# A change to a kernel

A Trainium2 kernel in raw Bass. Each change is traced through the code before it is run; then its result is given, and at the end why.

## The inputs

From the reference program:

~~~python
kernel_name = 'mk_decoder_preln_d1_seqx_r4_a8ff14'
~~~

The reference program's inputs, by name, type and shape:

~~~text
x: float32 [8, 512, 256]
ctx_1024: float32 [8, 512, 256]
L0_attn_Wqkv: float32 [256, 768]
L0_attn_bqkv: float32 [768]
L0_attn_Wln: float32 [256, 256]
L0_attn_bln: float32 [256]
L0_xattn_Wq: float32 [1024, 256]
L0_xattn_bq: float32 [1024]
L0_xattn_Wk: float32 [1024, 256]
L0_xattn_bk: float32 [1024]
L0_xattn_Wv: float32 [1024, 256]
L0_xattn_bv: float32 [1024]
L0_xattn_Wo: float32 [256, 1024]
L0_xattn_bo: float32 [256]
L0_ffn_router_w: float32 [256, 16]
L0_ffn_router_b: float32 [16]
L0_ffn_w1: float32 [16, 256, 512]
L0_ffn_b1: float32 [16, 512]
L0_ffn_w2: float32 [16, 512, 256]
L0_ffn_b2: float32 [16, 256]
~~~

## The kernel

This version passes the check below. Parts that the changes do not touch are left out, as marked.

~~~python
from contextlib import ExitStack
import numpy as np
import concourse.bass as bass
from concourse import mybir
F32 = mybir.dt.float32
F32R = mybir.dt.float32r
BF16 = mybir.dt.bfloat16
I32 = mybir.dt.int32
ACT = mybir.ActivationFunctionType
ALU = mybir.AluOpType
AX = mybir.AxisListType
P = 128
B, S, D = 8, 512, 256
N_TILES = S // P
KC = D // P
# ... lines 16 to 23 left out
RT = ROWS // P
# ... lines 25 to 33 left out
ID, GATE = D, D + 1
# ... lines 35 to 38 left out
NY, NT = 3, 5
ADD_STEP = 16 * RT
ADDS_FROM = 16 * N_TILES * TOPK * ((B - 1) // NY)
LN_EPS, EPS_SUM, EPS_NORM = 1e-5, 1e-7, 1e-12
# ... lines 43 to 53 left out
    def of(self, event):
        assert self.order[self.given] == event, (self.sem, self.order[self.given], event)
        self.given += 1
        return self.sem
class Waits:
    def __init__(self, engine):
        self.engine, self.passed = engine, {}
    def wait_ge(self, signal, event, when=True):
        if when and self.passed.get(id(signal), 0) < signal.value[event]:
            self.engine.wait_ge(signal.sem, signal.value[event])
            self.passed[id(signal)] = signal.value[event]
class Phase:
    def __init__(self, nc, stack, sems, name):
        self.nc, self.stack, self.sems, self.name = nc, stack, sems, name
    def sb(self, name, shape, dtype=F32):
        return self.stack.enter_context(self.nc.sbuf_tensor(f"{self.name}_{name}", shape, dtype))
    def bank(self, name):
# ... lines 71 to 79 left out
        sb = lambda name, shape, dtype=F32: stack.enter_context(nc.sbuf_tensor(f"ahead_{name}", shape, dtype))
# ... lines 81 to 83 left out
        self.bqT, self.bkT, self.bvT = (sb(name, [P, PAIRS]) for name in ("bqT", "bkT", "bvT"))
# ... lines 85 to 94 left out
        sb = lambda name, shape, dtype=F32: stack.enter_context(nc.sbuf_tensor(f"kept_{name}", shape, dtype))
        self.xn3 = sb("xn3", [P, N_TILES, PAY])
        self.rows_i = [sb(f"rows{i}", [P, N_TILES, TOPK], I32) for i in range(2)]
        self.x_in = [sb(f"x{i}", [P, RT, PAY]) for i in range(2)]
# ... lines 99 to 103 left out
class Tables:
# ... lines 105 to 113 left out
    def count_tiles(self, dve, w, done, part, kept, count):
        one, tiles, cum = (self.scr[:, i, :] for i in range(3))
        mult, add, sub = ALU.mult, ALU.add, ALU.subtract
# ... lines 117 to 130 left out
        for at, (first, n) in LATE_W2:
# ... lines 132 to 141 left out
    def find_owners(self, dve, w, done, part, number, kept):
        one, tiles, cum, hit = (self.scr[:, i, :] for i in range(4))
        owner, before, row, some, meets_1, meets_2, used = (self.of_tile[:, i:i + 1] for i in range(7))
        mult, add, sub = ALU.mult, ALU.add, ALU.subtract
# ... lines 146 to 151 left out
        dve.tensor_reduce(before, tiles, AX.X, add).then_inc(done.of("before"), 1)
# ... lines 153 to 162 left out
    def find_rows(self, dve, w, done, part, number, kept, count, ahead=None):
        cum = self.scr[:, 2, :]
        owner, before, row, some, meets_1, meets_2, used = (self.of_tile[:, i:i + 1] for i in range(7))
        mult, add, sub = ALU.mult, ALU.add, ALU.subtract
# ... lines 167 to 201 left out
            dve.tensor_tensor(kept.used[:, 1:E], cum[:, 1:E], cum[:, 0:E - 1], op=sub).then_inc(done.of("part"), 1)
# ... lines 203 to 207 left out
    def give_out(self, dve, done, part, bank, ahead, routing):
# ... lines 209 to 211 left out
        for back in (1, 2):
            skip = back if part == 0 else 0
            dve.tensor_tensor(routing["landed"][back - 1][:, first + skip:first + n], bank[0:1, (1 + back) * P + skip:(1 + back) * P + n],
                              ahead.landed_before[:, first + skip - back:first + n - back], op=ALU.add
                              ).then_inc(done.of(("landed", back)), 1)
def split3(a, b):
    (ah, al), (bh, bl) = a, b
    return ((al, bh), (ah, bl), (ah, bh))
def f32(ap):
    return ap.bitcast(F32)
def row_of(vector, n):
    return vector.rearrange("(a n) -> a n", a=1).broadcast_to([P, n])
def over_tiles(row, tiles):
    return row.rearrange("p (a c) -> p a c", a=1).broadcast_to([P, tiles, row.shape[1]])
def over_columns(ap, n):
    return ap.rearrange("p (t a) -> p t a", a=1).broadcast_to([P, ap.shape[1], n])
def first_attention(nc, sems, d, x1_dram, W, ahead, routing):
    with ExitStack() as stack:
        p = Phase(nc, stack, sems, "a1")
        sb, signal, landed = p.sb, p.counts, p.landed
        cols = lambda name, n=D: sb(name, [P, N_TILES, n])
        pair = lambda name, shape: tuple(sb(f"{name}_{part}", shape, F32R) for part in ("hi", "lo"))
        x1_both = sb("x1_both", [P, 2, N_TILES * D])
# ... lines 235 to 255 stand in the diff
        sq_q, sq_k, sq4 = [cols(f"sq_q{i}") for i in range(2)], cols("sq_k"), sb("sq4", [P, D])
        s2 = [sb(f"s2_{i}", [P, N_TILES, 2]) for i in range(2)]
        s4, qf = [sb(f"s4_{i}", [P, N_TILES]) for i in range(2)], sb("qf", [P, N_TILES])
        k2, k4, k2s = cols("k2"), cols("k4"), pair("k2s", [P, N_TILES, D])
        knorm, k4_rows = sb("knorm", [P, KC]), sb("k4_rows", [P, 2, D])
        T = [p.bank(f"T{i}") for i in range(2)]
        work = [p.bank(f"work{i}") for i in range(4)]
        KV, NB = p.bank("KV"), p.bank("NB")
        chunks = [(name, c) for name in W for c in range(KC)]
        batches, inputs = list(range(B)), list(range(B + 1))
        halves = [(b, u) for b in batches for u in range(2)]
        tiles = [(b, t) for b in batches for t in range(N_TILES)]
# ... lines 268 to 274 stand in the diff
        const = signal("const", ["zero", "ident"])
        ones_set = signal("ones_set", ["zeros_qk", "ones_qk", "power", "ones", "half"])
# ... lines 277 to 285 stand in the diff
        xT_pe, xT_hi, xT_lo = (signal(n, in_blocks) for n in ("xT_pe", "xT_hi", "xT_lo"))
        work_pe, work_ev = signal("work_pe", turns), signal("work_ev", [key for key in turns if key[0] != "qk"])
        v_hi, v_lo, xb_ev = (signal(n, halves) for n in ("v_hi", "v_lo", "xb_ev"))
        squared = signal("squared", [(b, t, part) for b, t in tiles for part in ("k", "q", "q4")])
        s2_eps, s2_inv, k2_ev = (signal(n, halves) for n in ("s2_eps", "s2_inv", "k2_ev"))
# ... lines 291 to 299 stand in the diff
        chunk_hi, chunk_lo = signal("chunk_hi", range(len(chunks))), signal("chunk_lo", range(len(chunks)))
        x1_back, ctx_in, ctx_hi, ctx_lo = landed("x1_back", [0]), landed("ctx_in", [0]), signal("ctx_hi", [0]), signal("ctx_lo", [0])
        small_in = landed("small_in", ["bqT", "bkT", "bvT", "bo", "rw", "rb"])
# ... lines 303 to 305 left out
        x_of = lambda b: x_in[b % 3] if b < B else ahead.x1_0
        chunk_of = lambda b: b - 1 if 1 <= b <= len(chunks) else None
        def sync(sp):
            w = Waits(sp)
            load = lambda b: sp.dma_start(x_in[b % 3][:], d['x'][b].rearrange("(t p) c -> p t c", p=P)
                                          ).then_inc(x_loaded[b % 3].of(b), 16)
# ... lines 312 to 318 stand in the diff
            load(1)
            w.wait_ge(b2_zero, 0)
            for i, at in enumerate(GATE_AT):
                sp.dma_start(b2[at:at + E], d['b2']).then_inc(b2_in.of(i), 16)
            for name, tile in (("bq", ahead.bqT), ("bk", ahead.bkT), ("bv", ahead.bvT)):
                sp.dma_start(tile[:], d[name].rearrange("(k p) -> p k", p=P), allow_slow_non_contiguous=True
                             ).then_inc(small_in.of(name + "T"), 16)
            sp.dma_start(ahead.bo, row_of(d['bo'], D)).then_inc(small_in.of("bo"), 16)
            sp.dma_start(ahead.rw[:], rows('router_w')).then_inc(small_in.of("rw"), 16)
            sp.dma_start(ahead.rb[:], row_of(d['router_b'], E)).then_inc(small_in.of("rb"), 16)
            for b in range(B + 1):
                k = chunk_of(b)
                if k is not None:
                    name, c = chunks[k]
                    w.wait_ge(w_lo, "wvT")
                    w.wait_ge(chunk_lo, k - 1, k >= 1)
                    sp.dma_start(chunk_in, d[name][c * P:(c + 1) * P, :]).then_inc(chunk_loaded.of(k), 16)
                if b == len(chunks) + 1:
                    w.wait_ge(chunk_lo, len(chunks) - 1)
                    sp.dma_start(ahead.ctx32[:], rows_of_ctx(0)).then_inc(ctx_in.of(0), 16)
# ... lines 339 to 347 left out
        def tensor(pe, project_early):
            w = Waits(pe)
            def turn(key):
                i = turn_at[key]
                before = turns[i - 4] if i >= 4 else None
                if before is not None and before[0] == "qk":
                    w.wait_ge(squared, (*before[1:], "q"))
                elif before is not None:
                    w.wait_ge(work_ev, before)
                return bank_of(key)
            def transpose_x(b):
                w.wait_ge(x_norm, b)
                for c in range(KC):
                    w.wait_ge(sqT_hi, (b - 2, c), b >= 2)
                    w.wait_ge(sqT_lo, (b - 2, c), b >= 2)
                    w.wait_ge(xT_lo, (b - 1, c), b == 1)
                    for t in range(N_TILES):
                        m = pe.transpose(T[c][:, t * P:(t + 1) * P], xn[:, t, c * P:(c + 1) * P], ident[:])
                    m.then_inc(xT_pe.of((b, c)), 1)
            def combine_weights():
                w.wait_ge(w_lo, "wvT")
                for c in range(KC):
                    for k in range(KC):
                        for i, (a, ww) in enumerate(split3(WvT, Wln)):
                            m = pe.matmul(KV[:, c * D:(c + 1) * D], a[:, k, c * P:(c + 1) * P], ww[:, k, :],
                                          start=(k == 0 and i == 0), stop=(k == KC - 1 and i == 2))
                m.then_inc(vl_pe.of("weight"), 1)
                w.wait_ge(w_lo, "bvB")
                for k in range(KC):
                    for i, (a, ww) in enumerate(split3(bvB, Wln)):
# ... lines 378 to 411 stand in the diff
                        w.wait_ge(xT_hi, (b, c))
                        w.wait_ge(xT_lo, (b, c))
                        for t in range(N_TILES):
                            m = pe.transpose(T[c][:, t * P:(t + 1) * P], sq_q[done % 2][:, t, c * P:(c + 1) * P], ident[:])
                        m.then_inc(sqT_pe.of((done, c)), 1)
# ... lines 417 to 464 stand in the diff
                    w.wait_ge(kvl_hi, (done, KC - 1))
                    w.wait_ge(kvl_lo, (done, KC - 1))
                    for u in range(2):
                        bank = turn(("y", done, u))
                        for t in (2 * u, 2 * u + 1):
                            for c in range(KC):
                                for i, (a, ww) in enumerate(split3(sqT, kvl)):
                                    m = pe.matmul(bank[:, (t % 2) * D:(t % 2 + 1) * D], a[:, c, t * P:(t + 1) * P],
                                                  ww[:, c, :], start=(c == 0 and i == 0),
                                                  stop=(c == KC - 1 and i == 2))
                        m.then_inc(work_pe.of(("y", done, u)), 1)
# ... lines 476 to 482 stand in the diff
            def square(b, u):
                w.wait_ge(sqT_pe, (b - 2, KC - 1), b >= 2)
                w.wait_ge(qf_ev, b - 2, b >= 2)
                w.wait_ge(k2_ev, (b - 1, u), b >= 1)
                for t in (2 * u, 2 * u + 1):
                    w.wait_ge(work_pe, ("qk", b, t))
                    act.activation(sq_k[:, t, :], bank_of(("qk", b, t))[:, D:512], ACT.Square, accum_out=s2[b % 2][:, t, 1:2]
                                   ).then_inc(squared.of((b, t, "k")), 1)
                    act.activation(sq_q[b % 2][:, t, :], bank_of(("qk", b, t))[:, 0:D], ACT.Square, accum_out=s2[b % 2][:, t, 0:1]
                                   ).then_inc(squared.of((b, t, "q")), 1)
                    w.wait_ge(squared, (b, t, "q"))
                    act.activation(sq4[:], sq_q[b % 2][:, t, :], ACT.Square, accum_out=s4[b % 2][:, t:t + 1]
# ... lines 495 to 503 stand in the diff
                w.wait_ge(kv_pe, b - 1, b >= 1)
                act.activation(k2s[0][:, ts, :], k2[:, ts, :], ACT.Copy).then_inc(k2_hi.of((b, u)), 1)
            def fourth(b, u):
                ts = slice(2 * u, 2 * u + 2)
# ... lines 508 to 514 stand in the diff
            act.activation(warm[:], power[:], ACT.Identity)
            w.wait_ge(wqkv_in, "in")
            w.wait_ge(w_mean_of, "neg")
# ... lines 518 to 525 stand in the diff
            act.activation(WvT[0][:], wvT32, ACT.Copy).then_inc(w_hi.of("wvT"), 1)
            w.wait_ge(bvT_in, "in")
            act.activation(bvB[0], over_columns(bvT[:], P), ACT.Copy).then_inc(w_hi.of("bvB"), 1)
            transpose_x(0)
            for b in range(B + 1):
# ... lines 531 to 537 stand in the diff
                    split_v(b, 0)
                if done >= 0:
                    w.wait_ge(work_pe, ("y", done - 1, 1) if done >= 1 else None, done >= 1)
# ... lines 541 to 549 stand in the diff
                if k is not None:
                    name, c = chunks[k]
                    w.wait_ge(chunk_loaded, k)
                    w.wait_ge(chunk_scaled, k, name == "WqT")
                    act.activation(W[name][0][:, c, :], chunk_in, ACT.Copy).then_inc(chunk_hi.of(k), 1)
                if b == len(chunks) + 1:
                    w.wait_ge(ctx_in, 0)
                    act.activation(ahead.cT0[0][:], ahead.ctx32[:], ACT.Copy).then_inc(ctx_hi.of(0), 1)
                if b < B:
# ... lines 559 to 567 stand in the diff
                    transpose_x(b + 1)
                if b < B:
                    split_v(b, 1)
                    split_k(b, 1)
                    fourth(b, 1)
        def vector(dve):
            w = Waits(dve)
            sub, add, mult = ALU.subtract, ALU.add, ALU.mult
# ... lines 576 to 587 left out
            def normalise(b):
                w.wait_ge(x_rstd, b)
                w.wait_ge(xT_pe, (b - 1, KC - 1), b >= 1)
                for t in range(N_TILES):
# ... lines 592 to 609 stand in the diff
                w.wait_ge(squared, (b, 2 * u + 1, "q4"))
                dve.tensor_scalar(inv[:, ts, :], inv[:, ts, :], EPS_SUM, None, add).then_inc(s2_eps.of((b, u)), 1)
                w.wait_ge(s2_eps, (b, u))
                dve.reciprocal(inv[:, ts, :], inv[:, ts, :]).then_inc(s2_inv.of((b, u)), 1)
# ... lines 614 to 620 left out
            def add_fourth(b):
                w.wait_ge(k4_ev, (b, 1))
                w.wait_ge(nb_pe, b - 1, b >= 1)
                dve.tensor_tensor(k4_rows[:], k4[:, 0:2, :], k4[:, 2:4, :], op=add).then_inc(k4_sum.of(b), 1)
            def split_k(b, u):
                ts = slice(2 * u, 2 * u + 2)
                w.wait_ge(kv_pe, b - 1, b >= 1)
                w.wait_ge(k2_hi, (b, u))
                dve.tensor_tensor(k2s[1][:, ts, :], k2[:, ts, :], f32(k2s[0][:, ts, :]), op=sub).then_inc(k2_lo.of((b, u)), 1)
# ... lines 630 to 667 left out
            def center_bias():
                hi_row, lo_row = slice(0, 1), slice(HD // 2, HD // 2 + 1)
                w.wait_ge(bqkv_in, "in")
                dve.tensor_reduce(b_mean[:], bias[:, 0:512].rearrange("p (j n) -> p j n", j=2), AX.X, add
                                  ).then_inc(b_mean_of.of("sum"), 1)
                w.wait_ge(b_mean_of, "sum")
                dve.tensor_scalar(b_mean[:], b_mean[:], -1.0 / D, None, mult).then_inc(b_mean_of.of("neg"), 1)
                w.wait_ge(b_mean_of, "neg")
                for j in range(2):
                    i = dve.tensor_scalar(bias[:, j * D:(j + 1) * D], bias[:, j * D:(j + 1) * D], b_mean[:, j:j + 1], None, add)
                i.then_inc(b_mean_of.of("centered"), 1)
                w.wait_ge(b_mean_of, "centered")
                w.wait_ge(ones_set, "ones_qk")
                dve.tensor_copy(bias_qk[hi_row, :], bias[hi_row, 0:512]).then_inc(b_mean_of.of("hi"), 1)
                dve.tensor_copy(bias_qk[lo_row, :], bias[lo_row, 0:512]).then_inc(b_mean_of.of("again"), 1)
                w.wait_ge(b_mean_of, "again")
                dve.tensor_tensor(bias_qk[lo_row, :], bias[lo_row, 0:512], f32(bias_qk[lo_row, :]), op=sub
                                  ).then_inc(b_mean_of.of("lo"), 1)
                dve.tensor_copy(ones_r[:], ones_qk[:]).then_inc(b_mean_of.of("ones"), 1)
            center_bias()
            find_mean(0)
            w.wait_ge(wqkv_in, "in")
            dve.tensor_reduce(w_mean[:], stage[:, :, 0:512].rearrange("p k (j n) -> p k j n", j=2), AX.X, add
                              ).then_inc(w_mean_of.of("sum"), 1)
            w.wait_ge(w_mean_of, "sum")
# ... lines 693 to 706 stand in the diff
            w.wait_ge(w_hi, "wvT")
            dve.tensor_tensor(WvT[1][:], wvT32, f32(WvT[0][:]), op=sub).then_inc(w_lo.of("wvT"), 1)
            w.wait_ge(w_hi, "bvB")
            dve.tensor_tensor(bvB[1], over_columns(bvT[:], P), f32(bvB[0]), op=sub).then_inc(w_lo.of("bvB"), 1)
            find_mean(1)
            for b in range(B + 1):
                done = b - 1
                if done >= 0:
                    add_fourth(done)
# ... lines 716 to 729 stand in the diff
                    get_b2_ready()
                if b == 2:
# ... lines 732 to 736 left out
                if done >= 0:
                    w.wait_ge(work_pe, ("y", done - 1, 1) if done >= 1 else None, done >= 1)
                    for c in range(KC):
                        w.wait_ge(sqT_hi, (done, c))
                        dve.tensor_tensor(sqT[1][:, c, :], T[c][:], f32(sqT[0][:, c, :]), op=sub).then_inc(sqT_lo.of((done, c)), 1)
                if b < B:
# ... lines 743 to 763 stand in the diff
                        w.wait_ge(kvl_hi, (done, c))
# ... lines 765 to 771 stand in the diff
                    take_y(done, 0)
# ... lines 773 to 776 left out
        def gpsimd(pool):
# ... lines 778 to 781 left out
            def add_x(b, u):
# ... lines 783 to 794 stand in the diff
                               pattern=[[-1, P]], channel_multiplier=1).then_inc(const.of("ident"), 1)
            pool.memset(f32(bias_qk[:]), 0.0).then_inc(ones_set.of("zeros_qk"), 1)
            pool.memset(ones_qk[:], 1.0).then_inc(ones_set.of("ones_qk"), 1)
            pool.memset(power[:], -0.5).then_inc(ones_set.of("power"), 1)
            pool.memset(ones[:], 1.0).then_inc(ones_set.of("ones"), 1)
# ... lines 800 to 820 left out
                pool.memset(ahead.sentinel[:, :, i_:i_ + 1], float(-1 - i_))
# ... lines 822 to 827 stand in the diff
                    add_x(b, 0)
                if 1 <= b < B:
                    find_mean(b + 1)
                if done >= 0:
                    w.wait_ge(kn_max, done)
                    pool.tensor_tensor(knorm[:], knorm[:], power[:, 0:KC], op=ALU.pow).then_inc(kn_inv.of(done), 1)
                k = chunk_of(b)
                if k is not None:
# ... lines 836 to 838 left out
                    pool.tensor_tensor(lo, chunk_in, f32(hi), op=ALU.subtract).then_inc(chunk_lo.of(k), 1)
                if b == len(chunks) + 1:
                    w.wait_ge(ctx_hi, 0)
                    pool.tensor_tensor(ahead.cT0[1][:], ahead.ctx32[:], f32(ahead.cT0[0][:]), op=ALU.subtract).then_inc(ctx_lo.of(0), 1)
                if b == B:
                    w.wait_ge(x_norm, B)
                    w.wait_ge(small_in, "rb")
                    pool.tensor_tensor(ahead.x1_0[:], ahead.x1_0[:], over_tiles(ahead.bo, N_TILES), op=ALU.add).then_inc(bo_added.of(0), 1)
                if b < B:
# ... lines 848 to 853 stand in the diff
ROWS_OF = {3: (3,), 2: (2,), 1: (1, 0)}
PROB_AT = {3: 0, 2: 512, 1: 896, 0: 1152}
# ... lines 856 to 859 left out
TURNS = (((0, (0,)),), ((0, (1, 3)),), ((1, (0,)),), ((1, (1, 3)),), ((0, (2,)), (1, (2,))))
# ... lines 861 to 864 left out
OF_LOAD = {e_: i for i, (first, last) in enumerate(LOAD_W2) for e_ in range(first, last)}
# ... lines 866 to 880 left out
def attention_plan():
    plan = [("begin", None), ("project_k", 0), ("project_v", (0, 0)), ("project_q", 0), ("project_v", (0, 1))]
    high_w2, low_w2 = ((lambda *mine, step=step: [(step, e_) for e_ in mine]) for step in ("high_w2", "low_w2"))
    for n in range(B * PAIRS + 1):
        b, p = divmod(n, PAIRS)
        done, coming = b - 1, b + 1
        turns = [("turn", (n - 1, i)) for i in range(len(TURNS))] if n >= 1 else []
# ... lines 888 to 939 left out
        for step, at in steps:
# ... lines 941 to 946 left out
def cross_attention(nc, sems, spent, d, x1_dram, x1_stored, out, rows_dram, routing, W, projecting, ahead, kept, hold, plan):
    with ExitStack() as stack:
        p = Phase(nc, stack, sems, "xa")
        sb, signal, landed = p.sb, p.counts, p.landed
# ... lines 951 to 953 left out
        cols = lambda n: sb(n, [P, N_TILES, D])
        ident, xn, ctx32, power = ahead.ident, ahead.xn, ahead.ctx32, ahead.power
        bqT, bkT, bvT, bo, rw, rb = ahead.bqT, ahead.bkT, ahead.bvT, ahead.bo, ahead.rw, ahead.rb
# ... lines 957 to 964 left out
        xT = ahead.xT0
# ... lines 966 to 982 left out
        own = lambda name, shape, dtype=F32: heads.enter_context(nc.sbuf_tensor(f"xa_{name}", shape, dtype))
# ... lines 984 to 998 left out
        batches = list(range(B))
        coming = batches[1:]
        blocks, coming_blocks = ([(b, c) for b in bs for c in range(KC)] for bs in (batches, coming))
# ... lines 1002 to 1006 left out
        turns = [(n, i) for n in pairs for i in range(len(TURNS))]
# ... lines 1008 to 1044 left out
        bank_of, turn = {}, 0
        freed_by, alone_after, last_alone = [], {}, (s_exp, (B * PAIRS - 1, 1, 1))
        for step, at in plan:
# ... lines 1048 to 1057 left out
        def bank(step, at):
# ... lines 1059 to 1061 left out
        def sync(sp, w, step, at):
# ... lines 1063 to 1074 left out
            elif step == "fill":
                part, e_ = at
# ... lines 1077 to 1079 left out
                rows = rows_dram[first:last, :].rearrange("(n p a) c -> p n a c", p=P, a=RT)
# ... lines 1081 to 1096 left out
        def tensor(pe, w, step, at):
# ... lines 1098 to 1164 left out
            elif step == "turn":
                n, turn = at
# ... lines 1167 to 1176 left out
            elif step == "weigh":
                pair = at
# ... lines 1179 to 1249 left out
        def scalar(act, w, step, at):
# ... lines 1251 to 1276 left out
            elif step == "soften":
# ... lines 1278 to 1282 left out
                for odd in range(2):
                    for i in ROWS_OF[blk]:
                        col, width = SCORE_COL[i], (i + 1) * P
                        m = act.activation(prob[n % 2][:, odd, PROB_AT[i]:PROB_AT[i] + width],
                                           SB[slot[at]][:, odd, col:col + width], ACT.Exp,
                                           bias=nmax[n % 2][:, i, odd:odd + 1], accum_out=sums[n % 2][:, i, odd:odd + 1])
                    m.then_inc(s_exp.of((n, blk, odd)), 1)
            elif step == "turn":
                n, turn = at
# ... lines 1292 to 1351 left out
        def vector(dve, w, step, at):
# ... lines 1353 to 1411 left out
            elif step == "even":
# ... lines 1413 to 1417 left out
                for odd in range(2):
                    for i in ROWS_OF[blk]:
                        part = prob[n % 2][:, odd, PROB_AT[i]:PROB_AT[i] + (i + 1) * P]
                        m = dve.tensor_scalar(part, part, sums[n % 2][:, i, odd:odd + 1], None, ALU.mult)
                m.then_inc(s_norm.of(at), 1)
            elif step == "output":
                b, g, u = at
                ts, x = slice(2 * u, 2 * u + 2), x1[b % 2]
# ... lines 1426 to 1460 left out
                dve.tensor_reduce(red[:], pr, AX.X, ALU.add).then_inc(r_dve.of((b, "sum")), 1)
# ... lines 1462 to 1493 left out
                dve.tensor_tensor(gate, pr, over_columns(red[:], E), op=ALU.mult).then_inc(r_dve.of((b, "weight")), 1)
# ... lines 1495 to 1512 left out
            elif step == "add_b2":
                b, u = at
                ts = slice(2 * u, 2 * u + 2)
# ... lines 1516 to 1553 left out
        def gpsimd(pool, w, step, at):
# ... lines 1555 to 1586 left out
            elif step == "scatter":
                b, part, n, blk = at
# ... lines 1589 to 1601 left out
CHAIN_AT, CHAIN_END = 6, 15
LATE_ROOM = 552
def experts(nc, sems, d, rows_dram, out, routing, held, ahead, kept, gone):
    with ExitStack() as stack:
        p = Phase(nc, stack, sems, "ex")
        sb, signal, landed = p.sb, p.counts, p.landed
# ... lines 1608 to 1621 left out
        x_in = [*kept.x_in, *(xn3[:].rearrange("p (i a) c -> p i a c", a=RT)[:, i] for i in range(2))]
        w1, xT = [w1_of(0), w1_1], [xT_of(0), xT1]
        y.append(y_of(2))
        XB = [p.bank(f"X{i}") for i in range(2)]
        HB = [p.bank(f"H{i}") for i in range(4)]
# ... lines 1627 to 1643 left out
        bank_of = {j: 0 if CHAIN_AT <= j < CHAIN_END else j % 2 for j in tiles}
# ... lines 1645 to 1675 left out
        def tensor(pe, w, step, j):
# ... lines 1677 to 1693 left out
            elif step == "hidden":
# ... lines 1695 to 1702 left out
                for u in range(FC // 2):
                    bank = HB[2 * (j % 2) + u]
# ... lines 1705 to 1726 left out
        def scalar(act, w, step, j):
# ... lines 1728 to 1747 left out
            elif step == "results":
# ... lines 1749 to 1752 left out
                for a in range(RT):
                    w.wait_ge(y_pe, (j, a))
                    act.activation(y[j % NY][:, a, :], YB[a][:, 0:D], ACT.Copy,
                                   scale=tail[j % NT][:, a, bass.ds(own + GATE - D, 1)]).then_inc(y_ev.of((j, a)), 1)
# ... lines 1757 to 1820 left out
    sb = lambda n, shape, dt=F32: stack.enter_context(nc.sbuf_tensor("routing_" + n, shape, dt))
# ... lines 1822 to 1824 left out
def decoder_layer(nc, d, out):
    with ExitStack() as stack:
# ... lines 1827 to 1832 left out
        cT0, xT0 = (tuple(projecting.enter_context(nc.sbuf_tensor(f"ahead_{name}_{part}", [P, KC, S], F32R, side="right"))
# ... lines 1834 to 1837 left out
        first = early.enter_context(nc.semaphore("first"))
# ... lines 1839 to 1915 left out
~~~

## The check

Each version is built for the chip and then run in the instruction-level simulator with its race detector on. The run must end, and the outputs must be finite and agree with the reference within bounds. A version can fail by a data race, a semaphore race, a deadlock, NaN or inf, wrong values, a read of memory that it has not written, or a refusal by the build. The simulator fills memory that was never written with NaN and refuses most reads of bytes that still belong to an earlier tile.

## Change 1, to the kernel above

~~~diff
--- before.py
+++ after.py
@@ -235,21 +235,21 @@
         ident, power, xn = ahead.ident, ahead.power, ahead.xn
         chunk_in = ahead.ctx32[:].rearrange("p k s -> p (k s)")
         wln32, wvT32 = (chunk_in[:, i * KC * D:(i + 1) * KC * D].rearrange("p (k n) -> p k n", k=KC) for i in range(2))
-        Wall = pair("wall", [P, KC, 2 * 512])
-        Wln, kvT, kvl = (pair(name, [P, KC, D]) for name in ("wln", "kvT", "kvl"))
-        WvT, bvB = kvT, tuple(part[:, :, 0:P] for part in kvl)
-        bias, bvT, bln = sb("bias", [P, 2 * 512]), sb("bvT", [P, KC]), sb("bln", [P, D])
+        Wall = pair("wall", [P, KC, 3 * D])
+        Wln, WvT, kvl = (pair(name, [P, KC, D]) for name in ("wln", "wvT", "kvl"))
+        bvB = tuple(part[:, :, 0:P] for part in kvl)
+        bias, bvT, bln, bvl = sb("bias", [P, 512]), sb("bvT", [P, KC]), sb("bln", [P, D]), sb("bvl", [P, D])
         w_mean, b_mean = sb("w_mean", [P, KC, 2]), sb("b_mean", [P, 2])
         x_in = [cols(f"x{i}") for i in range(3)]
         x1 = [x1_both[:, i, :].rearrange("p (t c) -> p t c", c=D) for i in range(2)]
-        stage = x1_both[:].rearrange("p i n -> p (i n)")[:, 0:KC * 768].rearrange("p (k n) -> p k n", k=KC)
+        stage = x1_both[:].rearrange("p i n -> p (i n)")[:, 0:KC * 512].rearrange("p (k n) -> p k n", k=KC)
         stats, mv = sb("ln_stats", [P, N_TILES, 6]), sb("ln_mv", [P, N_TILES, 2])
         rstd = sb("ln_rstd", [P, N_TILES])
         ones, half = sb("ones", [P, 2]), sb("half", [P, N_TILES])
         identb, maskb = sb("identb", [P, P], BF16), sb("maskb", [P, P], BF16)
         b2, b2_hi = sb("b2", [P, D]), sb("b2_hi", [P, D], F32R)
         warm = sb("warm", [P, N_TILES])
-        vv, bias_qk, ones_r = cols("vv", 512), sb("bias_qk", [P, 512], F32R), sb("ones_r", [P, P], F32R)
+        vl, bias_qk, ones_r = cols("vl"), sb("bias_qk", [P, 512], F32R), sb("ones_r", [P, P], F32R)
         ones_qk = sb("ones_qk", [P, P])
         xT, sqT = ahead.xT0, pair("sqT", [P, KC, S])
         v = [pair(f"v{i}", [P, N_TILES, D]) for i in range(2)]
@@ -268,7 +268,7 @@
         blocks, in_blocks = ([(b, c) for b in bs for c in range(KC)] for bs in (batches, inputs))
         turns = []
         for b in range(B + 1):
-            turns += [(kind, b, t) for u in range(2) for kind in ("qk", "vv") for t in (2 * u, 2 * u + 1)] if b < B else []
+            turns += [at for u in range(2) for at in (("qk", b, 2 * u), ("qk", b, 2 * u + 1), ("vl", b, u))] if b < B else []
             turns += [("y", b - 1, u) for u in range(2)] if b >= 1 else []
         turn_at = {key: i + 2 * (key[:2] == ("y", B - 1)) for i, key in enumerate(turns)}
         bank_of = lambda key: work[turn_at[key] % 4]
@@ -277,9 +277,9 @@
         wqkv_in, wln_in, wvT_in = (landed(n, ["in"]) for n in ("wqkv_in", "wln_in", "wvT_in"))
         bqkv_in, bvT_in, bln_in = (landed(n, ["in"]) for n in ("bqkv_in", "bvT_in", "bln_in"))
         w_mean_of, b_mean_of = signal("w_mean_of", ["sum", "neg"]), signal("b_mean_of", ["sum", "neg", "centered", "hi", "again", "lo", "ones"])
-        w_hi, w_lo = signal("w_hi", ["qkv", "wln", "wvT", "bvB"]), signal("w_lo", ["qkv", "wln", "wvT", "bvB"])
+        w_hi, w_lo = signal("w_hi", ["qk", "wln", "wvT", "bvB"]), signal("w_lo", ["qk", "wln", "wvT", "bvB"])
         vl_pe, vl_hi, vl_lo = (signal(n, ["weight"]) for n in ("vl_pe", "vl_hi", "vl_lo"))
-        vl_bias = signal("vl_bias", ["product", "sum"])
+        vl_bias = signal("vl_bias", ["product", "taken"])
         x_loaded = [landed(f"x_loaded{i}", batches[i::3]) for i in range(3)]
         x_stats, x_mv, x_var = (signal(n, inputs) for n in ("x_stats", "x_mv", "x_var"))
         x_rstd, x_norm = signal("x_rstd", inputs), signal("x_norm", inputs)
@@ -291,9 +291,9 @@
         k2_hi, k2_lo, k4_ev = (signal(n, halves) for n in ("k2_hi", "k2_lo", "k4_ev"))
         s4_root, s4_a, s4_b, s4_c, qf_ev = (signal(n, batches) for n in ("s4_root", "s4_a", "s4_b", "s4_c", "qf_ev"))
         sqT_pe, sqT_hi, sqT_lo = (signal(n, blocks) for n in ("sqT_pe", "sqT_hi", "sqT_lo"))
-        kv_pe, kv_hi, kv_lo, nb_pe = (signal(n, batches) for n in ("kv_pe", "kv_hi", "kv_lo", "nb_pe"))
+        kv_pe, nb_pe, x_biased = (signal(n, batches) for n in ("kv_pe", "nb_pe", "x_biased"))
         k4_sum, kn_max, kn_inv = signal("k4_sum", batches), signal("kn_max", batches), signal("kn_inv", batches)
-        kvl_pe, kvl_hi, kvl_lo = (signal(n, blocks) for n in ("kvl_pe", "kvl_hi", "kvl_lo"))
+        kvl_hi, kvl_lo = signal("kvl_hi", blocks), signal("kvl_lo", blocks)
         x1_stored = [landed(f"x1_stored{i}", batches[i::2]) for i in range(2)]
         chunk_loaded = landed("chunk_loaded", range(len(chunks)))
         chunk_scaled = signal("chunk_scaled", [i for i, (name, _) in enumerate(chunks) if name == "WqT"])
@@ -312,7 +312,7 @@
             rows = lambda name: d[name].rearrange("(k p) n -> p k n", p=P)
             rows_of_ctx = lambda b: d['ctxT'][b].rearrange("(k p) s -> p k s", p=P)
             load(0)
-            sp.dma_start(stage[:], rows('Wqkv')).then_inc(wqkv_in.of("in"), 16)
+            sp.dma_start(stage[:], d['Wqkv'][:, 0:512].rearrange("(k p) n -> p k n", p=P)).then_inc(wqkv_in.of("in"), 16)
             sp.dma_start(wln32[:], rows('Wln')).then_inc(wln_in.of("in"), 16)
             sp.dma_start(wvT32[:], rows('WvT1')).then_inc(wvT_in.of("in"), 16)
             sp.dma_start(bln[:], row_of(d['bln'], D)).then_inc(bln_in.of("in"), 16)
@@ -378,34 +378,37 @@
                         m = pe.matmul(NB[:, 0:D], a[:, k, :], ww[:, k, :], start=(k == 0 and i == 0),
                                       stop=(k == KC - 1 and i == 2))
                 m.then_inc(vl_bias.of("product"), 1)
-            def project(b, kind, *ts):
+            def project_qk(b, *ts):
                 w.wait_ge(xT_hi, (b, KC - 1))
                 w.wait_ge(xT_lo, (b, KC - 1))
-                w.wait_ge(w_lo, "qkv")
-                if kind == "vv":
-                    w.wait_ge(vl_hi, "weight")
-                    w.wait_ge(vl_lo, "weight")
-                at = slice(0, 512) if kind == "qk" else slice(512, 1024)
+                w.wait_ge(w_lo, "qk")
                 for t in ts:
-                    bank = turn((kind, b, t))
+                    bank = turn(("qk", b, t))
                     for c in range(KC):
                         for i, (a, ww) in enumerate(split3(xT, Wall)):
-                            m = pe.matmul(bank[:], a[:, c, t * P:(t + 1) * P], ww[:, c, at],
-                                          start=(c == 0 and i == 0), stop=(kind == "vv" and c == KC - 1 and i == 2))
-                    if kind == "qk":
-                        w.wait_ge(b_mean_of, "ones")
-                        m = pe.matmul(bank[:], ones_r[:], bias_qk[:], start=False, stop=True)
-                    m.then_inc(work_pe.of((kind, b, t)), 1)
+                            pe.matmul(bank[:], a[:, c, t * P:(t + 1) * P], ww[:, c, 0:512], start=(c == 0 and i == 0), stop=False)
+                    w.wait_ge(b_mean_of, "ones")
+                    pe.matmul(bank[:], ones_r[:], bias_qk[:], start=False, stop=True).then_inc(work_pe.of(("qk", b, t)), 1)
+            def project_vl(b, u):
+                w.wait_ge(vl_hi, "weight")
+                w.wait_ge(vl_lo, "weight")
+                bank = turn(("vl", b, u))
+                for t in (2 * u, 2 * u + 1):
+                    for c in range(KC):
+                        for i, (a, ww) in enumerate(split3(xT, Wall)):
+                            m = pe.matmul(bank[:, (t % 2) * D:(t % 2 + 1) * D], a[:, c, t * P:(t + 1) * P], ww[:, c, 512:768],
+                                          start=(c == 0 and i == 0), stop=(c == KC - 1 and i == 2))
+                m.then_inc(work_pe.of(("vl", b, u)), 1)
             w.wait_ge(const, "ident")
             transpose_x(0)
             for b in range(B + 1):
                 done = b - 1
                 if b < B:
-                    project(b, "qk", 0, 1)
+                    project_qk(b, 0, 1)
                 if b == 0:
                     combine_weights()
                 if b < B:
-                    project(b, "vv", 0, 1)
+                    project_vl(b, 0)
                 if done >= 0:
                     for c in range(KC):
                         w.wait_ge(squared, (done, N_TILES - 1, "q4"))
@@ -417,48 +420,35 @@
                     if b == B:
                         w.wait_ge(chunk_lo, len(chunks) - 1)
                         w.wait_ge(ctx_lo, 0)
-                        w.wait_ge(work_ev, ("vv", B - 1, 2))
+                        w.wait_ge(squared, (B - 1, N_TILES - 1, "q"))
                         project_early("project_k", 0)
                     w.wait_ge(k2_hi, (done, 1))
                     w.wait_ge(k2_lo, (done, 1))
                     w.wait_ge(v_hi, (done, 1))
                     w.wait_ge(v_lo, (done, 1))
-                    w.wait_ge(vl_hi, "weight")
+                    w.wait_ge(vl_bias, "taken")
+                    w.wait_ge(kn_max, done - 1, done >= 1)
                     w.wait_ge(kvl_hi, (done - 1, KC - 1), done >= 1)
                     w.wait_ge(kvl_lo, (done - 1, KC - 1), done >= 1)
                     for c in range(KC):
                         for t in range(N_TILES):
-                            for i, (a, ww) in enumerate(split3(v[done % 2], k2s)):
-                                m = pe.matmul(KV[:, c * D:(c + 1) * D], a[:, t, c * P:(c + 1) * P], ww[:, t, :],
+                            for i, (a, ww) in enumerate(split3(k2s, v[done % 2])):
+                                m = pe.matmul((KV, NB)[c][:, 0:D], a[:, t, c * P:(c + 1) * P], ww[:, t, :],
                                               start=(t == 0 and i == 0), stop=(t == N_TILES - 1 and i == 2))
                     m.then_inc(kv_pe.of(done), 1)
                     w.wait_ge(k4_sum, done)
                     w.wait_ge(ones_set, "ones")
-                    w.wait_ge(vl_bias, "sum")
-                    w.wait_ge(kn_max, done - 1, done >= 1)
                     for c in range(KC):
                         for t in range(2):
-                            m = pe.matmul(NB[:, 2 * c:2 * c + 2], k4_rows[:, t, c * P:(c + 1) * P], ones[:], start=(t == 0), stop=(t == 1))
+                            m = pe.matmul(NB[:, D + 2 * c:D + 2 * c + 2], k4_rows[:, t, c * P:(c + 1) * P], ones[:], start=(t == 0), stop=(t == 1))
                     m.then_inc(nb_pe.of(done), 1)
                 if b < B:
-                    project(b, "qk", 2, 3)
-                    project(b, "vv", 2)
+                    project_qk(b, 2, 3)
+                    project_vl(b, 1)
+                    transpose_x(b + 1)
                 else:
-                    w.wait_ge(work_ev, ("vv", B - 1, 3))
+                    w.wait_ge(work_ev, ("vl", B - 1, 1))
                     project_early("project_v", (0, 0))
-                if done >= 0:
-                    w.wait_ge(kv_hi, done)
-                    w.wait_ge(kv_lo, done)
-                    w.wait_ge(kn_max, done)
-                    for c in range(KC):
-                        for k in range(KC):
-                            for i, (a, ww) in enumerate(split3(kvT, Wln)):
-                                m = pe.matmul((KV, NB)[c][:, 0:D], a[:, k, c * P:(c + 1) * P], ww[:, k, :],
-                                              start=(k == 0 and i == 0), stop=(k == KC - 1 and i == 2))
-                        m.then_inc(kvl_pe.of((done, c)), 1)
-                if b < B:
-                    project(b, "vv", 3)
-                    transpose_x(b + 1)
                 if done >= 0:
                     w.wait_ge(sqT_hi, (done, KC - 1))
                     w.wait_ge(sqT_lo, (done, KC - 1))
@@ -476,7 +466,7 @@
         def scalar(act):
             w = Waits(act)
             def transpose_x(b):
-                w.wait_ge(work_pe, ("vv", b - 1, N_TILES - 1) if b >= 1 else None, b >= 1)
+                w.wait_ge(work_pe, ("vl", b - 1, 1) if b >= 1 else None, b >= 1)
                 for c in range(KC):
                     w.wait_ge(xT_pe, (b, c))
                     act.activation(xT[0][:, c, :], T[c][:], ACT.Copy).then_inc(xT_hi.of((b, c)), 1)
@@ -495,9 +485,9 @@
                                    ).then_inc(squared.of((b, t, "q4")), 1)
             def split_v(b, u):
                 ts = slice(2 * u, 2 * u + 2)
-                w.wait_ge(work_ev, ("vv", b, 2 * u + 1))
+                w.wait_ge(work_ev, ("vl", b, u))
                 w.wait_ge(kv_pe, b - 2, b >= 2)
-                act.activation(v[b % 2][0][:, ts, :], vv[:, ts, 0:D], ACT.Copy).then_inc(v_hi.of((b, u)), 1)
+                act.activation(v[b % 2][0][:, ts, :], vl[:, ts, :], ACT.Copy).then_inc(v_hi.of((b, u)), 1)
             def split_k(b, u):
                 ts = slice(2 * u, 2 * u + 2)
                 w.wait_ge(k2_ev, (b, u))
@@ -508,7 +498,7 @@
                 w.wait_ge(k2_ev, (b, u))
                 w.wait_ge(k4_sum, b - 1, b >= 1)
                 act.activation(k4[:, ts, :], k2[:, ts, :], ACT.Square).then_inc(k4_ev.of((b, u)), 1)
-            act.dma_start(bias[:, 0:768], row_of(d['bqkv'], 768)).then_inc(bqkv_in.of("in"), 16)
+            act.dma_start(bias[:], row_of(d['bqkv'][0:512], 512)).then_inc(bqkv_in.of("in"), 16)
             act.dma_start(bvT[:], d['bqkv'][512:768].rearrange("(k p) -> p k", p=P),
                           allow_slow_non_contiguous=True).then_inc(bvT_in.of("in"), 16)
             w.wait_ge(ones_set, "power")
@@ -518,8 +508,8 @@
             for c in range(KC):
                 for j in range(2):
                     js = slice(j * D, (j + 1) * D)
-                    act.activation(Wall[0][:, c, js], stage[:, c, js], ACT.Identity, bias=w_mean[:, c, j:j + 1])
-            act.activation(Wall[0][:, :, 512:768], stage[:, :, 512:768], ACT.Copy).then_inc(w_hi.of("qkv"), 1)
+                    i = act.activation(Wall[0][:, c, js], stage[:, c, js], ACT.Identity, bias=w_mean[:, c, j:j + 1])
+            i.then_inc(w_hi.of("qk"), 1)
             w.wait_ge(wln_in, "in")
             act.activation(Wln[0][:], wln32, ACT.Copy).then_inc(w_hi.of("wln"), 1)
             w.wait_ge(wvT_in, "in")
@@ -531,7 +521,7 @@
                 done = b - 1
                 if b == 0:
                     w.wait_ge(vl_pe, "weight")
-                    act.activation(Wall[0][:, :, 768:1024], KV[:].rearrange("p (k n) -> p k n", k=KC), ACT.Copy
+                    act.activation(Wall[0][:, :, 512:768], KV[:].rearrange("p (k n) -> p k n", k=KC), ACT.Copy
                                    ).then_inc(vl_hi.of("weight"), 1)
                 if b < B:
                     square(b, 0)
@@ -541,9 +531,6 @@
                     for c in range(KC):
                         w.wait_ge(sqT_pe, (done, c))
                         act.activation(sqT[0][:, c, :], T[c][:], ACT.Copy).then_inc(sqT_hi.of((done, c)), 1)
-                    w.wait_ge(kv_pe, done)
-                    act.activation(kvT[0][:], KV[:].rearrange("p (k n) -> p k n", k=KC), ACT.Copy
-                                   ).then_inc(kv_hi.of(done), 1)
                 if b < B:
                     split_k(b, 0)
                 k = chunk_of(b)
@@ -559,9 +546,10 @@
                     fourth(b, 0)
                     square(b, 1)
                 if done >= 0:
+                    w.wait_ge(kv_pe, done)
                     w.wait_ge(kn_inv, done)
+                    w.wait_ge(work_pe, ("y", done - 1, 1) if done >= 1 else None, done >= 1)
                     for c in range(KC):
-                        w.wait_ge(kvl_pe, (done, c))
                         act.activation(kvl[0][:, c, :], (KV, NB)[c][:, 0:D], ACT.Copy, scale=knorm[:, c:c + 1]
                                        ).then_inc(kvl_hi.of((done, c)), 1)
                 if b < B:
@@ -592,18 +580,18 @@
                     i = dve.tensor_scalar(xn[:, t, :], x_of(b)[:, t, :], mv[:, t, 0:1], rstd[:, t:t + 1], sub, mult)
                 i.then_inc(x_norm.of(b), 1)
             def transpose_x(b):
-                w.wait_ge(work_pe, ("vv", b - 1, N_TILES - 1) if b >= 1 else None, b >= 1)
+                w.wait_ge(work_pe, ("vl", b - 1, 1) if b >= 1 else None, b >= 1)
                 for c in range(KC):
                     w.wait_ge(xT_hi, (b, c))
                     dve.tensor_tensor(xT[1][:, c, :], T[c][:], f32(xT[0][:, c, :]), op=sub).then_inc(xT_lo.of((b, c)), 1)
-            def take_vv(b, t):
-                w.wait_ge(vl_bias, "sum")
-                w.wait_ge(v_hi, (b - 1, t // 2), b >= 1)
-                w.wait_ge(v_lo, (b - 1, t // 2), b >= 1)
-                w.wait_ge(xb_ev, (b - 1, t // 2), b >= 1)
-                w.wait_ge(work_pe, ("vv", b, t))
-                dve.tensor_tensor(vv[:, t, :], bank_of(("vv", b, t))[:], bias[:, 512:1024], op=add
-                                  ).then_inc(work_ev.of(("vv", b, t)), 1)
+            def take_vl(b, u):
+                w.wait_ge(vl_bias, "taken")
+                w.wait_ge(v_hi, (b - 1, u), b >= 1)
+                w.wait_ge(v_lo, (b - 1, u), b >= 1)
+                w.wait_ge(xb_ev, (b - 1, u), b >= 1)
+                w.wait_ge(work_pe, ("vl", b, u))
+                dve.tensor_tensor(vl[:, 2 * u:2 * u + 2, :], bank_of(("vl", b, u))[:].rearrange("p (t c) -> p t c", c=D),
+                                  over_tiles(bvl, 2), op=add).then_inc(work_ev.of(("vl", b, u)), 1)
             def scale_k(b, u):
                 ts = slice(2 * u, 2 * u + 2)
                 inv = s2[b % 2]
@@ -693,14 +681,13 @@
             dve.tensor_scalar(w_mean[:], w_mean[:], -1.0 / D, None, mult).then_inc(w_mean_of.of("neg"), 1)
             normalise(0)
             w.wait_ge(w_mean_of, "neg")
-            w.wait_ge(w_hi, "qkv")
+            w.wait_ge(w_hi, "qk")
             for c in range(KC):
                 for j in range(2):
                     js = slice(j * D, (j + 1) * D)
-                    dve.scalar_tensor_tensor(Wall[1][:, c, js], stage[:, c, js], w_mean[:, c, j:j + 1],
+                    i = dve.scalar_tensor_tensor(Wall[1][:, c, js], stage[:, c, js], w_mean[:, c, j:j + 1],
                                              f32(Wall[0][:, c, js]), op0=add, op1=sub)
-            dve.tensor_tensor(Wall[1][:, :, 512:768], stage[:, :, 512:768], f32(Wall[0][:, :, 512:768]), op=sub
-                              ).then_inc(w_lo.of("qkv"), 1)
+            i.then_inc(w_lo.of("qk"), 1)
             transpose_x(0)
             w.wait_ge(w_hi, "wln")
             dve.tensor_tensor(Wln[1][:], wln32, f32(Wln[0][:]), op=sub).then_inc(w_lo.of("wln"), 1)
@@ -716,14 +703,12 @@
                 if b < B:
                     if b == 0:
                         w.wait_ge(vl_hi, "weight")
-                        dve.tensor_tensor(Wall[1][:, :, 768:1024], KV[:].rearrange("p (k n) -> p k n", k=KC),
-                                          f32(Wall[0][:, :, 768:1024]), op=sub).then_inc(vl_lo.of("weight"), 1)
-                        w.wait_ge(bln_in, "in")
+                        dve.tensor_tensor(Wall[1][:, :, 512:768], KV[:].rearrange("p (k n) -> p k n", k=KC),
+                                          f32(Wall[0][:, :, 512:768]), op=sub).then_inc(vl_lo.of("weight"), 1)
                         w.wait_ge(vl_bias, "product")
-                        dve.tensor_tensor(bias[:, 768:1024], NB[:, 0:D], bln[:], op=add).then_inc(vl_bias.of("sum"), 1)
+                        dve.tensor_copy(bvl[:], NB[:, 0:D]).then_inc(vl_bias.of("taken"), 1)
                         normalise(1)
-                    for t in range(2):
-                        take_vv(b, t)
+                    take_vl(b, 0)
                 if 1 <= b < B:
                     find_mean(b + 1)
                 if b == 1:
@@ -743,21 +728,15 @@
                     scale_k(b, 0)
                 if 1 <= b < B:
                     normalise(b + 1)
-                if done >= 0:
-                    w.wait_ge(kv_hi, done)
-                    dve.tensor_tensor(kvT[1][:], KV[:].rearrange("p (k n) -> p k n", k=KC), f32(kvT[0][:]), op=sub
-                                      ).then_inc(kv_lo.of(done), 1)
                 if b < B:
                     split_k(b, 0)
                 if done >= 0:
                     w.wait_ge(nb_pe, done)
                     w.wait_ge(kvl_hi, (done - 1, KC - 1), done >= 1)
-                    dve.tensor_scalar(knorm[:], NB[:, 0:4].rearrange("p (c j) -> p c j", j=2)[:, :, 0], EPS_NORM ** 2, None, ALU.max
+                    dve.tensor_scalar(knorm[:], NB[:, D:D + 4].rearrange("p (c j) -> p c j", j=2)[:, :, 0], EPS_NORM ** 2, None, ALU.max
                                       ).then_inc(kn_max.of(done), 1)
                 if done >= 0:
                     weigh_q(done)
-                if b < B:
-                    take_vv(b, 2)
                 if done >= 0:
                     w.wait_ge(kn_inv, done)
                     for c in range(KC):
@@ -765,7 +744,7 @@
                         dve.scalar_tensor_tensor(kvl[1][:, c, :], (KV, NB)[c][:, 0:D], knorm[:, c:c + 1],
                                                  f32(kvl[0][:, c, :]), op0=mult, op1=sub).then_inc(kvl_lo.of((done, c)), 1)
                 if b < B:
-                    take_vv(b, 3)
+                    take_vl(b, 1)
                     transpose_x(b + 1)
                     scale_k(b, 1)
                 if done >= 0:
@@ -783,12 +762,17 @@
                 ts = slice(2 * u, 2 * u + 2)
                 w.wait_ge(v_hi, (b, u))
                 w.wait_ge(kv_pe, b - 2, b >= 2)
-                pool.tensor_tensor(v[b % 2][1][:, ts, :], vv[:, ts, 0:D], f32(v[b % 2][0][:, ts, :]), op=ALU.subtract
+                pool.tensor_tensor(v[b % 2][1][:, ts, :], vl[:, ts, :], f32(v[b % 2][0][:, ts, :]), op=ALU.subtract
                                    ).then_inc(v_lo.of((b, u)), 1)
+                w.wait_ge(x_biased, b)
+                pool.tensor_tensor(x_in[b % 3][:, ts, :], vl[:, ts, :], x_in[b % 3][:, ts, :], op=ALU.add
+                                   ).then_inc(xb_ev.of((b, u)), 1)
+            def add_bln(b):
+                w.wait_ge(bln_in, "in")
                 w.wait_ge(x_loaded[b % 3], b)
                 w.wait_ge(x_norm, b)
-                pool.tensor_tensor(x_in[b % 3][:, ts, :], vv[:, ts, D:512], x_in[b % 3][:, ts, :], op=ALU.add
-                                   ).then_inc(xb_ev.of((b, u)), 1)
+                pool.tensor_tensor(x_in[b % 3][:], x_in[b % 3][:], over_tiles(bln, N_TILES), op=ALU.add
+                                   ).then_inc(x_biased.of(b), 1)
             pool.memset(ident[:], 0.0).then_inc(const.of("zero"), 1)
             w.wait_ge(const, "zero")
             pool.affine_select(out=ident[:], in_=ident[:], compare_op=ALU.not_equal, fill=1.0, base=0,
@@ -822,6 +806,7 @@
             pool.memset(routing["count"][:], 0.0)
             pool.iota(ahead.landed_before[:].rearrange("a (n y) -> a n y", y=NY), [[ADD_STEP, -(-MOE_TILES // NY)], [0, NY]], base=ADDS_FROM,
                       channel_multiplier=0, allow_small_or_imprecise_dtypes=True)
+            add_bln(0)
             for b in range(B + 1):
                 done = b - 1
                 if b < B:
@@ -848,6 +833,8 @@
                     w.wait_ge(squared, (b, N_TILES - 1, "q4"))
                     pool.tensor_tensor(s4[b % 2][:], s4[b % 2][:], half[:], op=ALU.pow).then_inc(s4_root.of(b), 1)
                     add_x(b, 1)
+                if b + 1 < B:
+                    add_bln(b + 1)
         engines = {"tensor": tensor, "scalar": scalar, "vector": vector, "gpsimd": gpsimd, "sync": sync}
         return engines, x1_stored, {"work_ev": work_ev, "bo_added": bo_added}
 BLOCKS = (3, 2, 1)
~~~

### Trace

1. Hunks in order.
- Allocation: `Wall` 1024 to 768 columns, `WvT` its own pair in place of `kvT`, `bvB` over `kvl`, `bias` 512, new `bvl`, `stage` 512 wide, `vv` (512) becomes `vl` (256).
- Turns: `("vl", b, u)` replaces four `vv` turns per batch.
- Signals: `qkv` renamed `qk`; `vl_bias` gains "taken"; `kv_hi`, `kv_lo`, `kvl_pe` go; `x_biased` arrives.
- Sync and Scalar DMAs: `Wqkv` and `bqkv` sliced to 512.
- Tensor: `project_qk`, `project_vl`; the product goes straight into `(KV, NB)[c]`; norms move to `NB[:, D:D+4]`; early projection waits change.
- Scalar: `split_v` from `vl`; `kvT` copy dropped; `kvl` waits `kv_pe`, `kn_inv`, `y`.
- Vector: `take_vl`, `bvl` copy, `kvT` low part dropped, `take_vl(b, 1)` after `kvl`.
- Pool: `add_x` waits `x_biased`; new `add_bln`.

2. Algebra. Before, KV held v^T k, and `kvT^T Wln` gave, per chunk c, rows k and columns D. Now `split3(k2s, v)` with stationary `a[:, t, c*P:(c+1)*P]` and moving `ww[:, t, :]` gives k^T(v Wln), the same [P, D] per chunk. The stored v must therefore be v Wln with bias bv Wln: `take_vl` adds `bvl`, a copy of `NB[:, 0:D]`, without `bln`. The residual's missing `bln` comes from `add_bln`. Both sums equal the old ones; each product keeps three split terms, so precision stays close.

3. Turn numbers. Batch 0 takes 0 to 5; batch b of 1 to 7 starts at 6+8(b-1): qk0, qk1, vl0, qk2, qk3, vl1, y0, y1. Tensor issues in that order, so `of` meets its order. Vector gives vl0, vl1, then y0, y1, matching `work_ev`.
Batch 0: qk3 is 4 and waits on `squared` (0,0,"q"); vl1 is 5, waiting on (0,1,"q"). Batch 1: 6 waits on vl(0,0), 7 on qk(0,2), 8 on qk(0,3), 9 on vl(0,1), 10 on qk(1,0), 11 on qk(1,1), 12 on vl(1,0), 13 on qk(1,2). Batch 2: 16 waits on y(0,0), 17 on y(0,1), both released at the end of Vector's trip 1. No key waits on something later in its own chain.

4. Does the last batch land in the banks that `project_early` expects? Batch 7 starts at 54: qk0 bank 2, qk1 3, vl0 0, qk2 1, qk3 2, vl1 3, y(6,·) 60, 61 in banks 0, 1. y(7,·) at 62, 63 shifts by 2 to 64, 65: banks 0, 1, waiting on `turns[60]` and `turns[61]`. In the old numbering vv2 sat at 74 (bank 2) and vv3 at 75 (bank 3). The new waits, qk3's "q" (58, bank 2) and vl1 (59, bank 3), guard the same two banks. The body of `project_early` is left out, but the pairing agrees.

5. Once the bias product has been taken, PSUM bank NB has three users: the chunk 1 product, the norms, and their readers. Can Tensor write while somebody reads? Before the product Tensor waits for `vl_bias` "taken" (Vector's copy), `kn_max` (done-1), `kvl_hi` and `kvl_lo` (done-1). KV's first readers, `vl_hi` and `vl_lo`, were waited for in `project_vl`. Scalar's read needs `kn_inv(done)`, which Pool gives after `kn_max(done)`, which Vector gives after `nb_pe(done)`. So neither Tensor nor Vector's norm read overlaps it. Vector reads `(KV, NB)[c]` only after `kvl_hi(done, c)`, so while Scalar reads NB, Vector is on KV. No same-bank pair is left.

6. Do the norm groups' starts destroy the product? The Trainium skill's PSUM page says that the first matmul of a group clears written-bits over the bank, not data. The chunk 1 product is complete when the norms start, and nothing accumulates on it later. The two norm pairs run one after the other. The two halves of a `vl` bank behave alike.

7. `kvl` overwrite. Removed `kvl_pe` implied ordering against y(done-1). Scalar now has `w.wait_ge(work_pe, ("y", done - 1, 1)...`; Vector waits on the same event before `sqT[1]`, and on `kvl_hi`. At done = 0 `kvl` still holds `bvB`, read by Tensor in `combine_weights`, before `kv_pe(0)`. Covered.

8. `vl` and x. `take_vl(b, u)` waits for `v_hi`, `v_lo` and `xb_ev` of (b-1, u), all three readers. `add_bln(b)` writes `x_in[b % 3]` after `x_loaded` and `x_norm(b)`; the statistics precede `x_norm`. `add_x` waits `x_biased`, so Pool's successive instructions are ordered by a semaphore even across cores. Later `take_y` must follow `xb_ev`; its lines are left out and unchanged, and `xb_ev` is still the last writer.

9. Can `add_bln` deadlock? At the end of Pool trip b it waits on `x_norm(b+1)`. Vector gives that in trip b at `normalise(b + 1)`, before any wait on `nb_pe`; it needs `x_rstd(b+1)`, whose Pool part `find_mean(b + 1)` comes earlier in trip b (for 0 and 1 ahead of the loop, in left-out lines), and `xT_pe(b)`, from trip b-1. `add_bln(0)` needs `normalise(0)`, which needs nothing after it on Pool. No cycle.

10. Vector's trip with `take_vl(b, 1)` last: it waits for `kvl_hi(done)`, so on Scalar's `square(b, 1)`, so on Tensor's qk2 and qk3, which follow `nb_pe(done)`. Those turns need y(b-2, 1) and squared (b, 0), both earlier. Scalar's `split_k(b, 0)` waits `kv_pe(done)`, which precedes qk2. Then vl1 needs squared (b, 1). The chain ends.

11. Weight staging. `w_hi` "qk" now sits on the last of four Scalar instructions, `w_lo` likewise on Vector; the skill calls both queues strict FIFO. `Wall[..., 512:768]` is written by Scalar and Vector from KV before `vl_hi` and `vl_lo`. `project_vl` reads xT without its own wait, but `project_qk` ahead on Tensor waited for that batch, and `transpose_x(b+1)` waits on ("vl", b, 1).

12. Operands. `over_tiles(bvl, 2)` and `over_tiles(bln, N_TILES)` pass tensors without `[:]`, so the helper calls `rearrange` on a handle; elsewhere most calls slice first. No printed line refuses that method on a handle, and on the handle itself the helper uses only `rearrange` and `shape`. This remains a small build risk. `take_vl` has one PSUM input; `add_bln` is SBUF only. SBUF shrinks, semaphores fall in number.

13. Left-out users of `work_ev` outside this function may name keys; they cannot be checked. Weighing: no fault found. The riskiest access is the product into NB beside the norms, closed by `w.wait_ge(kn_max, done - 1, done >= 1)` and Scalar's `kn_inv`. A build refusal over the unsliced handles is the leading residual. The forecast is a pass.

Verdict before the run: it passes the check (chance of passing: 83 in 100).

### Result

The version passed the check. It also gave the right result on a Trainium2 chip.

## Why change 1 passed

A near version failed with a data race:

~~~text
PsumBankConflict: PSUM bank conflict (core 0): DVE READ(a1_KV) and the earlier Activation READ(a1_KV) both use PSUM bank 6, partitions 0-31, and nothing orders them: the earlier instruction is Activation instruction #53 and engine DVE is only synchronized with Activation instructions through #52.
Prior Instruction I-17472 : ACT Activation out=[dt.float32r@a1_kvl_hi_set+256:[[512, 128], [1, 256]]] in=[dt.float32@a1_KV_set+256:[[512, 128], [1, 256]], 0, dt.float32@a1_knorm_set+1:[[2, 128], [1, 1]], 0] func=ActivationFunctionType.Copy  update:S[a1_kvl_hi]++1
[cut]
~~~

From that version to this one:

~~~diff
--- before.py
+++ after.py
@@ -427,4 +427,6 @@
                     w.wait_ge(v_hi, (done, 1))
                     w.wait_ge(v_lo, (done, 1))
+                    w.wait_ge(vl_bias, "taken")
+                    w.wait_ge(kn_max, done - 1, done >= 1)
                     w.wait_ge(kvl_hi, (done - 1, KC - 1), done >= 1)
                     w.wait_ge(kvl_lo, (done - 1, KC - 1), done >= 1)
@@ -432,14 +434,12 @@
                         for t in range(N_TILES):
                             for i, (a, ww) in enumerate(split3(k2s, v[done % 2])):
-                                m = pe.matmul(KV[:, c * D:(c + 1) * D], a[:, t, c * P:(c + 1) * P], ww[:, t, :],
+                                m = pe.matmul((KV, NB)[c][:, 0:D], a[:, t, c * P:(c + 1) * P], ww[:, t, :],
                                               start=(t == 0 and i == 0), stop=(t == N_TILES - 1 and i == 2))
                     m.then_inc(kv_pe.of(done), 1)
                     w.wait_ge(k4_sum, done)
                     w.wait_ge(ones_set, "ones")
-                    w.wait_ge(vl_bias, "taken")
-                    w.wait_ge(kn_max, done - 1, done >= 1)
                     for c in range(KC):
                         for t in range(2):
-                            m = pe.matmul(NB[:, 2 * c:2 * c + 2], k4_rows[:, t, c * P:(c + 1) * P], ones[:], start=(t == 0), stop=(t == 1))
+                            m = pe.matmul(NB[:, D + 2 * c:D + 2 * c + 2], k4_rows[:, t, c * P:(c + 1) * P], ones[:], start=(t == 0), stop=(t == 1))
                     m.then_inc(nb_pe.of(done), 1)
                 if b < B:
@@ -551,5 +551,5 @@
                     w.wait_ge(work_pe, ("y", done - 1, 1) if done >= 1 else None, done >= 1)
                     for c in range(KC):
-                        act.activation(kvl[0][:, c, :], KV[:, c * D:(c + 1) * D], ACT.Copy, scale=knorm[:, c:c + 1]
+                        act.activation(kvl[0][:, c, :], (KV, NB)[c][:, 0:D], ACT.Copy, scale=knorm[:, c:c + 1]
                                        ).then_inc(kvl_hi.of((done, c)), 1)
                 if b < B:
@@ -734,5 +734,5 @@
                     w.wait_ge(nb_pe, done)
                     w.wait_ge(kvl_hi, (done - 1, KC - 1), done >= 1)
-                    dve.tensor_scalar(knorm[:], NB[:, 0:4].rearrange("p (c j) -> p c j", j=2)[:, :, 0], EPS_NORM ** 2, None, ALU.max
+                    dve.tensor_scalar(knorm[:], NB[:, D:D + 4].rearrange("p (c j) -> p c j", j=2)[:, :, 0], EPS_NORM ** 2, None, ALU.max
                                       ).then_inc(kn_max.of(done), 1)
                 if done >= 0:
@@ -742,5 +742,5 @@
                     for c in range(KC):
                         w.wait_ge(kvl_hi, (done, c))
-                        dve.scalar_tensor_tensor(kvl[1][:, c, :], KV[:, c * D:(c + 1) * D], knorm[:, c:c + 1],
+                        dve.scalar_tensor_tensor(kvl[1][:, c, :], (KV, NB)[c][:, 0:D], knorm[:, c:c + 1],
                                                  f32(kvl[0][:, c, :]), op0=mult, op1=sub).then_inc(kvl_lo.of((done, c)), 1)
                 if b < B:
~~~

The place most easily broken is the read of the product by two engines. Scalar writes `kvl[0]` from PSUM for c = 0, then c = 1. Vector waits for `w.wait_ge(kvl_hi, (done, c))`, so it starts on chunk 0 while Scalar may still be reading chunk 1.

In the near version both chunks sat in one bank, `KV[:, c * D:(c + 1) * D]`. Its message shows exactly this pair. The prior Scalar instruction reads `a1_KV_set+256` with `a1_knorm_set+1`, so it is chunk 1. Vector was synchronized only through Scalar's #52, and the chunk 1 read is #53.

Here `(KV, NB)[c][:, 0:D]` puts chunk 1 in NB. Vector on KV and Scalar on NB then hold different banks, and Vector reads chunk 1 in NB only after `kvl_hi` of chunk 1. The rule comes from the message and from the Trainium skill's PSUM page: two engines on one bank and quadrant collide, reads against reads included.

The move makes NB shared between the product and the norms. The norms therefore go to `NB[:, D:D + 4]`, and the waits on `vl_bias` "taken" and on `kn_max` of `done - 1` now stand before the product's matmuls.

The trace in hindsight. The forecast was right. Step 5 decided it: "while Scalar reads NB, Vector is on KV" is the very pair that the near version failed on. Step 13 instead ranks the norms beside the product as riskiest; that pair is real too, but no run shows it failing.

The turn numbers recount: batch 7 starts at 54, qk3 is 58 in bank 2, vl1 is 59 in bank 3, and the old vv2 and vv3 were 74 and 75.

Step 4 rested on the left-out body of `project_early`, step 8 on the left-out lines of `take_y`, and step 9 on Pool work ahead of the loop. The pass found no fault on those paths, and it settles step 12's doubt about unsliced `bvl` and `bln`. The correct result on the chip is reported separately.

To carry over. When a product split into chunks is drained by two engines in a chunk-by-chunk handoff, check that the chunk the first engine is still reading lies in another PSUM bank, or in other quadrants of the bank, than the one the second has been released to. If a chunk moves into a bank with other users, recheck their columns and move their waits ahead of its first write.
